# A change to a kernel

A Trainium2 kernel in raw Bass. Each change is traced through the code before it is run; then its result is given, and at the end why.

## The inputs

From the reference program:

~~~python
kernel_name = 'mk_adaln_ffn_d2_seqx_r8_a4fa26'
~~~

The reference program's inputs, by name, type and shape:

~~~text
x: float32 [4, 256, 128]
cond_1024: float32 [4, 128]
L0_cond_w_q: float32 [128, 128]
L0_cond_b_q: float32 [128]
L0_cond_w_k: float32 [128, 128]
L0_cond_b_k: float32 [128]
L0_cond_w_v: float32 [128, 128]
L0_cond_b_v: float32 [128]
L0_cond_w_o: float32 [128, 128]
L0_cond_b_o: float32 [128]
L0_cond_w_f1: float32 [128, 512]
L0_cond_b_f1: float32 [512]
L0_cond_w_f2: float32 [512, 128]
L0_cond_b_f2: float32 [128]
L0_cond_w_ada: float32 [128, 768]
L0_cond_b_ada: float32 [768]
L0_ffn_gate_w: float32 [64, 128]
L0_ffn_gate_bias: float32 [64]
L0_ffn_We_gate: float32 [64, 128, 64]
L0_ffn_We_up: float32 [64, 128, 64]
L0_ffn_We_down: float32 [64, 64, 128]
L0_ffn_Ws_gate: float32 [128, 64]
L0_ffn_Ws_up: float32 [128, 64]
L0_ffn_Ws_down: float32 [64, 128]
L1_cond_base_up: float32 [128, 128]
L1_cond_base_down: float32 [128, 128]
L1_cond_ln_gamma: float32 [128]
L1_cond_ln_beta: float32 [128]
L1_cond_W1: float32 [128, 128]
L1_cond_bias1: float32 [128]
L1_cond_W2: float32 [128, 4096]
L1_cond_bias2: float32 [4096]
L1_ffn_w_gate: float32 [384, 128]
L1_ffn_w_up: float32 [384, 128]
L1_ffn_w_down: float32 [128, 384]
~~~

## The kernel

This version passes the check below. Parts that the changes do not touch are left out, as marked.

~~~python
import math
from contextlib import ExitStack
import numpy as np
import concourse.bass as bass
from concourse import mybir
F32 = mybir.dt.float32
F32R = mybir.dt.float32r
I32 = mybir.dt.int32
ALU = mybir.AluOpType
ACT = mybir.ActivationFunctionType
X = mybir.AxisListType.X
EPS = 1e-7
# ... lines 13 to 20 left out
BIG = 1e30
def program(nc, a, out, cw_dram):
    x_d = a["x"].rearrange("b s d -> (b s) d")
    B, S, D = a["x"].shape
    TOK = B * S
    P = 128
    NT = TOK // P
# ... lines 28 to 30 left out
    FF = a["L0_cond_w_f1"].shape[1]
    KF = FF // P
    NE = a["L0_ffn_gate_w"].shape[0]
    NG = 8
    EG = NE // NG
# ... lines 36 to 41 left out
    HALF = 512
    PAIRS = NE // 2
    RING = 4
    WS = 4
    LAG = 3
    AHEAD = 2
    ctx = ExitStack()
    with ctx:
# ... lines 50 to 52 left out
        def sem(name):
            if name not in sems:
                sems[name] = ctx.enter_context(nc.semaphore(name))
            return sems[name]
        PS = ctx.enter_context(nc.psum_tensor("PS", [P, 8, HALF], F32))
        ident = sb("ident", [P, P])
# ... lines 59 to 70 left out
        w_f1 = sb("w_f1", [P, FF])
        b_f1 = sb("b_f1", [P, FF])
        w_f2 = sb("w_f2", [P, KF, D])
        b_f2 = sb("b_f2", [P, D])
        gate_w = sb("gate_w", [NE, D])
        gate_wT = sb("gate_wT", [P, NE])
        gate_b = sb("gate_b", [P, NE])
        ws_gate = sb("ws_gate", [P, 64])
        ws_up = sb("ws_up", [P, 64])
# ... lines 80 to 84 left out
        bias1 = sb("bias1", [P, 1])
# ... lines 86 to 89 left out
        q_w = sb("q_w", [P, 9, P])
        q_wT = sb("q_wT", [P, 9, P])
# ... lines 92 to 95 left out
        uT = sb("uT", [P, TOK])
        xT = sb("xT", [P, TOK])
        SQ = sb("SQ", [P, 3 * NT * D])
        qkv = sb("qkv", [P, 3, NT, D])
        BIG1 = sb("BIG1", [P, 2, NT * NH * 4 * HD])
        BIG2 = sb("BIG2", [P, NT * NH * 32])
        pexp = sb("pexp", [P, 4, 2 * HALF])
# ... lines 103 to 112 left out
        f1 = BIG1[:, 0, :].rearrange("p (t n) -> p t n", t=NT)
        f1T = BIG1[:, 1, :].rearrange("p (k n) -> p k n", k=KF)
        ringw = BIG1[:, 0, 0:RING * 3 * P].rearrange("p (s k n) -> p s k n", s=RING, k=3)
        ringc = BIG1[:, 1, :].rearrange("p (s n) -> p s n", s=RING)
        sil = SQ[:, 0:2 * HALF].rearrange("p (s n) -> p s n", s=2)
        tb = SQ[:, 2 * HALF:4 * HALF].rearrange("p (s n) -> p s n", s=2)
        hb = SQ[:, 4 * HALF:6 * HALF].rearrange("p (s n) -> p s n", s=2)
        hsplit = qkT[:, :, :, :, :].rearrange("p a b g n -> p (a b g n)")\
            .rearrange("p (s c n) -> p s c n", s=4, c=2)
        hTs = sb("hTs", [P, 2, TOK], F32R)
        wsplit = sb("wsplit", [P, WS, 3, 2, P], F32R)
# ... lines 124 to 129 stand in the diff
        cT = sb("cT", [P, B])
        hcT = sb("hcT", [P, B])
        nhf = nh[:, :, :].rearrange("p a n -> p (a n)")
        low = nhf[:, 0:HALF].rearrange("p (k b r) -> p k b r", k=4, b=B)
        lowT = nhf[:, HALF:2 * HALF].rearrange("p (k n) -> p k n", k=4)
        oaf = o_acc[:, :, :, :].rearrange("p t h c -> p (t h c)")
        down_e = oaf[:, 0:HALF].rearrange("p (b n) -> p b n", b=B)
        up_e = oaf[:, HALF:2 * HALF].rearrange("p (b n) -> p b n", b=B)
        gateF = BIG1[:, 0, 0:MI * TOK].rearrange("p (m n) -> p m n", m=MI)
        upF = BIG1[:, 1, 0:MI * TOK].rearrange("p (m n) -> p m n", m=MI)
        sgF = SQ[:, :].rearrange("p (m n) -> p m n", m=MI)
        g2F = qkv[:, :, :, :].rearrange("p a t d -> p a (t d)")
# ... lines 142 to 162 left out
        def pair_weights(sp, j, e0):
            for k, name in ((0, "L0_ffn_We_gate"), (1, "L0_ffn_We_up")):
                sp.dma_start(ringw[:, j, k, :].rearrange("p (e f) -> p e f", e=2),
                             a[name][bass.ds(e0, 2)].rearrange("e h f -> h e f")).then_inc(sem(f"w_loaded{j}"), 16)
            sp.dma_start(ringw[:, j, 2, :],
                         a["L0_ffn_We_down"][bass.ds(e0, 2)].rearrange("e f h -> (e f) h"))\
                .then_inc(sem(f"w_loaded{j}"), 16)
# ... lines 170 to 175 left out
        def _(sp):
# ... lines 177 to 186 left out
            for i, k in enumerate("qkv"):
# ... lines 188 to 190 left out
            sp.dma_start(bias1[:, :], a["L1_cond_bias1"].rearrange("(n a) -> n a", a=1),
# ... lines 192 to 196 left out
            load(q_w[:, 0:3, :], a["L1_ffn_w_up"].rearrange("(m p) i -> p m i", p=P), "ld_qw")
            load(q_w[:, 3:6, :], a["L1_ffn_w_gate"].rearrange("(m p) i -> p m i", p=P), "ld_qw")
            load(q_w[:, 6:9, :], a["L1_ffn_w_down"].rearrange("p (m i) -> p m i", m=3), "ld_qw")
            load(w_o[:, :], a["L0_cond_w_o"], "ld_o")
            load(b_o[:, :], row("L0_cond_b_o").to_broadcast([P, D]), "ld_o")
            load(w_f1[:, :], a["L0_cond_w_f1"], "ld_f1")
            load(b_f1[:, :], row("L0_cond_b_f1").to_broadcast([P, FF]), "ld_f1")
            load(w_f2[:, :, :], a["L0_cond_w_f2"].rearrange("(k p) n -> p k n", p=P), "ld_f2")
            load(b_f2[:, :], row("L0_cond_b_f2").to_broadcast([P, D]), "ld_f2")
            load(gate_b[:, :], row("L0_ffn_gate_bias").to_broadcast([P, NE]), "ld_gb")
            load(ws_gate[:, :], a["L0_ffn_Ws_gate"], "ld_sh")
            load(ws_up[:, :], a["L0_ffn_Ws_up"], "ld_sh")
            load(ws_down[:, :], a["L0_ffn_Ws_down"], "ld_sh")
            sp.wait_ge(sem("values_mm"), B * NH // 4)
            load(w2, a["L1_cond_W2"], "ld_w2")
            sp.wait_ge(sem("f2_mm"), 2)
            for j in range(RING):
                pair_weights(sp, j, 2 * j)
            sp.wait_ge(sem("cwT_ready"), 1)
            sp.dma_start(cw_dram, cwT[:, :]).then_inc(sem("cw_stored"), 16)
# ... lines 217 to 219 left out
            with sp.Fori(0, PAIRS // RING - 1) as it:
                for j in range(RING):
                    sp.wait_ge(sem("w_split"), RING * it + j + 1)
# ... lines 223 to 231 left out
        def _(pool):
            G = nc.gpsimd
            G.memset(ident[:, :], 0.0).then_inc(sem("pool_a"), 1)
# ... lines 235 to 238 left out
            G.affine_select(out=ident[:, :], in_=ident[:, :], compare_op=ALU.not_equal, fill=1.0, base=0,
# ... lines 240 to 248 left out
            for k in range(3):
                w = q_w[:, 3 * k:3 * k + 3, :].rearrange("p m (b c) -> p (m b) c", c=BLK)
                r = q_r[:, 12 * k:12 * k + 12].unsqueeze(2).to_broadcast([P, 12, BLK])
                s = q_s[:, 12 * k:12 * k + 12].unsqueeze(2).to_broadcast([P, 12, BLK])
                G.tensor_tensor(w, w, r, ALU.mult).then_inc(sem("wq_a"), 1)
                pool.wait_ge(sem("wq_a"), 3 * k + 1)
                G.tensor_scalar(w, w, ROUND, ROUND, ALU.add, ALU.subtract).then_inc(sem("wq_a"), 1)
                pool.wait_ge(sem("wq_a"), 3 * k + 2)
                G.tensor_tensor(w, w, s, ALU.mult).then_inc(sem("wq_a"), 1)
                pool.wait_ge(sem("wq_a"), 3 * k + 3)
            pool.wait_ge(sem("ar_ready"), 1)
            G.memset(low, 0.0).then_inc(sem("low_zero"), 1)
            def mixed(r, par, j, wait_slot=True):
# ... lines 262 to 264 left out
                G.tensor_tensor(hb[:, par, :], tb[:, par, :], ringc[:, j, par * HALF:(par + 1) * HALF], ALU.mult)\
                    .then_inc(sem("h_done"), 1)
            def expert_pair(it, j, peeled=False):
                pool.wait_ge(sem(f"mix_loaded{j}"), 32 * (it + 1))
                for par in range(2):
                    mixed(2 * (RING * it + j) + par, par, j, wait_slot=not (peeled and j == 0))
# ... lines 271 to 277 left out
        def _(pe):
            T = nc.tensor
# ... lines 280 to 282 left out
            for t in range(NT):
                m = T.transpose(PS[:, 6 + t // 4, (t % 4) * P:(t % 4 + 1) * P], xt[:, t, :], ident[:, :])
# ... lines 285 to 287 left out
            T.transpose(PS[:, 5, 0:B], cond[:, :], ident[0:B, 0:B]).then_inc(sem("condT_mm"), 1)
# ... lines 289 to 291 left out
            def modulation(b, c0, n, bank, col):
                T.matmul(PS[:, bank, col:col + n], condT[:, b:b + 1].to_broadcast([P, P]),
                         w_ada[:, c0:c0 + n], start=True, stop=False)
                return T.matmul(PS[:, bank, col:col + n], ones[0:1, :], b_ada[:, c0:c0 + n], start=False, stop=True)
# ... lines 296 to 300 left out
            T.transpose(PS[:, 5, 0:P], base_up[:, :], ident[:, :])
            T.transpose(PS[:, 5, P:P + NE], gate_w[:, :], ident[0:NE, 0:NE]).then_inc(sem("bup_mm"), 1)
            def transposed(src, ready, n, done):
                pe.wait_ge(sem(ready), n + 1)
                for t in range(4 * n, 4 * n + 4):
                    m = T.transpose(PS[:, n, (t % 4) * P:(t % 4 + 1) * P], src[:, t, :], ident[:, :])
                m.then_inc(sem(done), 1)
# ... lines 308 to 311 left out
            for t in range(NT):
# ... lines 313 to 316 left out
                T.matmul(PS[:, 2 + t % 2, 0:3 * D], uT[:, t * P:(t + 1) * P],
# ... lines 318 to 324 left out
            def qk_transposes(b):
                for i in range(TB):
                    for k, src in ((0, qs), (1, ks)):
# ... lines 328 to 331 left out
                        for g in range(4):
                            m = T.transpose(PS[:, 4, g * P:(g + 1) * P],
                                            src[:, b * TB + i, 4 * g:4 * g + 4, :, :]
                                            .rearrange("p h c d -> p (h c d)"), ident[:, :])
                        m.then_inc(sem("qkT_mm"), 1)
            NU = NH // 2
            def scores(n):
# ... lines 339 to 343 left out
                for kt in range(TB):
                    for j in range(2):
                        r0 = 32 * (2 * pr + j)
                        m = T.matmul(PS[:, 2 * (n % 2) + j, kt * S:(kt + 1) * S],
# ... lines 348 to 350 left out
            def values(grp):
# ... lines 352 to 356 left out
                for kt in range(TB):
                    for j in range(4):
                        m = T.matmul(PS[32 * j:32 * j + 32, 5 + grp % 2, 0:S],
# ... lines 360 to 363 left out
            def o_transposes(grp):
# ... lines 365 to 367 left out
                for i in range(TB):
                    m = T.transpose(PS[:, 7, (grp % 2) * S + i * P:(grp % 2) * S + (i + 1) * P],
                                    oT_sb[:, grp % 2, i * P:(i + 1) * P], ident[:, :])
# ... lines 371 to 387 left out
                transposed(u, "oh_ready", n, "ohT_mm")
            pe.wait_ge(sem("ld_o"), 32)
            for t in range(NT):
                if t % 4 == 0:
                    pe.wait_ge(sem("ohT_ready"), t // 4 + 1)
                m = T.matmul(PS[:, 2 + t // 4, (t % 4) * P:(t % 4 + 1) * P], uT[:, t * P:(t + 1) * P], w_o[:, :],
# ... lines 394 to 431 stand in the diff
                for r in range(R):
                    m = T.matmul(PS[:, 5, :].rearrange("p (k b r) -> p k b r", k=4, b=B)[:, k, :, r],
                                 w2v[:, k, :, r], hcT[:, :], start=True, stop=True)
            m.then_inc(sem("low_mm"), 1)
            pe.wait_ge(sem("low_ready"), 1)
            for k in range(4):
                m = T.transpose(PS[:, 6, k * P:(k + 1) * P], low[:, k, :, :].rearrange("p b r -> p (b r)"),
                                ident[:, :])
            m.then_inc(sem("lowT_mm"), 1)
            pe.wait_ge(sem("lowT_ready"), 1)
            for b in range(B):
                r0 = 32 * b
                T.matmul(PS[:, 4 + b, 0:P], lowT[r0:r0 + R, 2, :], lowT[r0:r0 + R, 3, :], start=True, stop=True)
# ... lines 445 to 455 stand in the diff
                if t % 4 == 0:
                    pe.wait_ge(sem("hT_ready"), t // 4 + 1)
# ... lines 458 to 472 stand in the diff
                                 skip_group_check=skip)
                return m
            def gate_up(q, par, j, first=False):
                x = hTs[:, :, par * HALF:(par + 1) * HALF]
                pe.wait_ge(sem("silu_done"), q - 1)
                three_pass(PS[:, par, :], wsplit[:, j, 0, :, :], x, P, True, True).then_inc(sem("gate_mm"), 1)
                pe.wait_ge(sem("t_done"), q - 1)
                three_pass(PS[:, 2 + par, :], wsplit[:, j, 1, :, :], x, P, True, True).then_inc(sem("up_mm"), 1)
            def down(q, slot, par, j, stop=False):
                pe.wait_ge(sem("lo_done"), q - 1)
# ... lines 483 to 497 stand in the diff
                if r % 2 == 0:
                    pe.wait_ge(sem("w_split"), r // 2 + 1)
                gate_up(r + 2, r % 2, r // 2 % WS)
            with pe.Fori(0, UNITS // STEP - 1) as it:
                for k in range(STEP):
                    if (k + LAG) % 2 == 0:
                        pe.wait_ge(sem("w_split"), STEP // 2 * it + (k + LAG) // 2 + 1)
                    gate_up(STEP * it + k + LAG + 2, (k + LAG) % 2, (k + LAG) // 2 % WS)
                    down(STEP * it + k + 2, k % 4, k % 2, k // 2 % WS)
            for k in range(STEP):
                r = UNITS - STEP + k
                if k + LAG < STEP:
                    if (k + LAG) % 2 == 0:
                        pe.wait_ge(sem("w_split"), (r + LAG) // 2 + 1)
# ... lines 512 to 514 left out
            for b in range(B):
                m = T.matmul(PS[:, b // 2, (b % 2) * S:(b % 2 + 1) * S], down_e[:, b, :], x1T[:, b * S:(b + 1) * S],
# ... lines 517 to 519 left out
            for b in range(B):
                if b % 2 == 0:
                    pe.wait_ge(sem("mid_ready"), b // 2 + 1)
                m = T.matmul(PS[:, 2 + b // 2, (b % 2) * S:(b % 2 + 1) * S], up_e[:, b, :],
# ... lines 524 to 526 left out
            for t in range(NT):
                m = T.transpose(PS[:, 4 + t // 4, (t % 4) * P:(t % 4 + 1) * P], x1T[:, t * P:(t + 1) * P], ident[:, :])
                if t % 4 == 3:
                    m.then_inc(sem("x1tok_mm"), 1)
            def spread_max(i):
                pe.wait_ge(sem("pmax_ready"), i + 1)
                T.matmul(PS[:, 7, (i % 4) * P:(i % 4 + 1) * P], gmx[:, i:i + 1].to_broadcast([P, P]), ident[:, :],
                         start=True, stop=True).then_inc(sem("max_mm"), 1)
            spread_max(0)
            for n in range(2 * MI):
# ... lines 537 to 540 left out
                T.matmul(PS[:, n, :], q_wT[:, 3 + n // 2, :], cq[:, n % 2 * HALF:(n % 2 + 1) * HALF],
                         start=True, stop=True).then_inc(sem("g_mm"), 1)
            for n in range(2 * MI):
                pe.wait_ge(sem("g_copied"), n + 1)
                T.matmul(PS[:, n, :], q_wT[:, n // 2, :], cq[:, n % 2 * HALF:(n % 2 + 1) * HALF],
# ... lines 546 to 550 left out
            for m in range(MI):
                pe.wait_ge(sem("oq_ready"), m + 1)
                for t in range(NT):
                    mm = T.matmul(PS[:, t // 4, (t % 4) * P:(t % 4 + 1) * P], gateF[:, m, t * P:(t + 1) * P],
                                  q_wT[:, 6 + m, :], start=(m == 0 and t % 4 == 0), stop=(m == MI - 1), skip_group_check=True)
# ... lines 556 to 558 left out
        def _(act):
            A = nc.scalar
            def copy_out(dst, bank, mm, value, done):
                act.wait_ge(sem(mm), value)
                A.activation(dst, PS[:, bank, :], ACT.Copy).then_inc(sem(done), 1)
            for n in range(2):
                copy_out(xT[:, n * HALF:(n + 1) * HALF], 6 + n, "xT_mm", n + 1, "xT_ready")
            act.wait_ge(sem("condT_mm"), 1)
            A.activation(condT[:, :], PS[:, 5, 0:B], ACT.Copy).then_inc(sem("condT_ready"), 1)
            act.wait_ge(sem("ld_x"), 16)
            A.activation(SQ[:, 0:TOK], flat(xt), ACT.Square).then_inc(sem("sqx_ready"), 1)
            act.wait_ge(sem("ada_mm"), 1)
            A.activation(ada[:, :, 0:2 * D], PS[:, 2:4, :].rearrange("p a (b n) -> p (a b) n", b=2), ACT.Copy)\
                .then_inc(sem("ada_ready"), 1)
            act.wait_ge(sem("bup_mm"), 1)
            A.activation(base_upT[:, :], PS[:, 5, 0:P], ACT.Copy).then_inc(sem("bup_ready"), 1)
            A.activation(gate_wT[:, :], PS[:, 5, P:P + NE], ACT.Copy).then_inc(sem("bup_ready"), 1)
# ... lines 576 to 581 stand in the diff
                act.wait_ge(sem(f"u{k + 1}_ready"), 2)
                A.activation(SQ[:, 0:TOK], flat(u), ACT.Square).then_inc(sem("squ_ready"), 1)
            norm_parts(0)
            for n in range(2):
                copy_out(uT[:, n * HALF:(n + 1) * HALF], n, "u1T_mm", n + 1, "u1T_ready")
            normed(0)
            for n in range(2):
                for k in range(3):
# ... lines 590 to 592 left out
                    A.activation(SQ[:, (k * NT + 4 * n) * D:(k * NT + 4 * n + 4) * D],
                                 qkv[:, k, 4 * n:4 * n + 4, :].rearrange("p t d -> p (t d)"), ACT.Square)\
                        .then_inc(sem("sqh_ready"), 1)
            for b in range(B):
                act.wait_ge(sem("ada2_mm"), b + 1)
                A.activation(ada[:, b, 2 * D:6 * D], PS[:, 4 + b, :], ACT.Copy).then_inc(sem("ada2_ready"), 1)
            for n in range(B * NH // 2):
                act.wait_ge(sem("scores_mm"), n + 1)
                if n >= 4:
                    act.wait_ge(sem("values_mm"), (n - 4) // 2 + 1)
                A.activation(pexp[:, n % 4, :], PS[:, 2 * (n % 2):2 * (n % 2) + 2, :].rearrange("p a n -> p (a n)"),
                             ACT.Exp, scale=1.0 / math.sqrt(HD)).then_inc(sem("exp_done"), 1)
            act.wait_ge(sem("on_ready"), 1)
            A.activation(SQ[:, 0:TOK], flat(ar), ACT.Square).then_inc(sem("sqo_ready"), 1)
            def projected(k):
                act.wait_ge(sem("ar_ready"), k + 1)
# ... lines 609 to 618 stand in the diff
            norm_parts(1)
            for n in range(2):
                copy_out(uT[:, n * HALF:(n + 1) * HALF], n, "u2T_mm", n + 1, "u2T_ready")
            normed(1)
            for t in range(NT):
                act.wait_ge(sem("f1T_mm"), t + 1)
                A.activation(f1T[:, :, t * P:(t + 1) * P], PS[:, t % 2, :].rearrange("p (k n) -> p k n", k=KF),
                             ACT.Copy).then_inc(sem("f1T_ready"), 1)
                if t == 0:
                    act.wait_ge(sem("nu_read"), 2)
                if t >= 2:
# ... lines 630 to 658 stand in the diff
            def high(r, par, slot, wait_slot=True):
                act.wait_ge(sem("h_done"), r + 1)
# ... lines 661 to 671 stand in the diff
                act.wait_ge(sem("t_done"), r + 1)
                silu(r + 2, par, P)
            def split_high(p, nj, turn, wait_slot=True):
                act.wait_ge(sem(f"w_loaded{nj}"), 48 * turn)
                if wait_slot:
                    act.wait_ge(sem("down_mm"), 2 * p)
                A.activation(wsplit[:, nj, :, 0, :], ringw[:, nj, :, :], ACT.Copy).then_inc(sem("w_high"), 1)
            def expert_units(it, first=False, last=False):
                for k in range(STEP):
# ... lines 681 to 684 left out
                    if k % 2 == 1 and not (last and j >= RING - AHEAD):
                        split_high(RING * it + j, (j + AHEAD) % RING, it + 1 + (j + AHEAD) // RING,
# ... lines 687 to 693 left out
            for n in range(2):
                act.wait_ge(sem("mid_mm"), n + 1)
                A.activation(midT[:, n * HALF:(n + 1) * HALF], PS[:, n, :], ACT.Gelu).then_inc(sem("mid_ready"), 1)
            for n in range(2):
                act.wait_ge(sem("x1tok_mm"), n + 1)
                A.activation(flat(x1tok)[:, n * HALF:(n + 1) * HALF], PS[:, 4 + n, :], ACT.Copy)\
                    .then_inc(sem("x1tok_ready"), 1)
            def rounded(dst, src, i):
                return A.activation(dst, src, ACT.Identity, bias=magic[:, 0:1], scale=qsc[:, i, 1:2])
            act.wait_ge(sem("qsc_ready"), 1)
            rounded(cq[:, HALF:TOK], cF[:, HALF:TOK], 0).then_inc(sem("cr_ready"), 1)
            for n in range(2 * MI):
                act.wait_ge(sem("g_mm"), n + 1)
                A.activation(gateF[:, n // 2, n % 2 * HALF:(n % 2 + 1) * HALF], PS[:, n, :], ACT.Copy)\
                    .then_inc(sem("g_copied"), 1)
            def up_copy(m):
                act.wait_ge(sem("u_mm"), 2 * m + 2)
                A.activation(upF[:, m, :], PS[:, 2 * m:2 * m + 2, :].rearrange("p a n -> p (a n)"), ACT.Copy)\
                    .then_inc(sem("u_copied"), 1)
            def sigmoid(m):
# ... lines 714 to 716 left out
                A.activation(sgF[:, m, :], gateF[:, m, :], ACT.Sigmoid, scale=qsc[:, 1, 2:3])\
                    .then_inc(sem("sig_ready"), 1)
            A.activation(sig_round[:, :], magic[:, :], ACT.Sigmoid).then_inc(sem("sig_table"), 1)
# ... lines 720 to 729 left out
            for m in range(MI):
                rounded(upF[:, m, :], upF[:, m, :], 2).then_inc(sem("ur_ready"), 1)
                act.wait_ge(sem("ur_ready"), m + 1)
                A.activation(upF[:, m, :], upF[:, m, :], ACT.Identity, bias=magic_neg[:, 0:1])\
# ... lines 734 to 737 left out
            act.wait_ge(sem("qsc_ready"), 5)
            for m in range(1, MI):
                rounded(sgF[:, m, :], sgF[:, m, :], 4).then_inc(sem("or_ready"), 1)
        @block.vector
        def _(dve):
            V = nc.vector
            steps = [0]
# ... lines 745 to 750 stand in the diff
                dve.wait_ge(sem(name), value)
            def rsqrt(y, s, t):
                step(V.tensor_scalar(y.bitcast(I32), s.bitcast(I32), -0.5, RSQRT_GUESS, ALU.mult, ALU.add))
                for _ in range(3):
                    step(V.tensor_tensor(t, y, y, ALU.mult))
                    step(V.scalar_tensor_tensor(t, t, -0.5, s, ALU.mult, ALU.mult))
# ... lines 757 to 761 left out
            def hyper_norm(k, src, shift, scale1):
# ... lines 763 to 765 left out
                tell(V.tensor_tensor(xc[:, :, :], src[:, :, :], over_d(s[:, 1, :]), ALU.subtract),
                     "xc_ready", k + 1)
                dve.wait_ge(sem("sqx_ready"), k + 1)
                step(V.tensor_reduce(s[:, 0, :], SQ[:, 0:TOK].rearrange("p (t d) -> p t d", t=NT), X, ALU.add))
# ... lines 770 to 784 left out
                step(V.tensor_reduce(s[:, 2, :], SQ[:, TOK:2 * TOK].rearrange("p (t d) -> p t d", t=NT), X, ALU.add))
                dve.wait_ge(sem("ln_ready"), k + 1)
                step(V.scalar_tensor_tensor(s[:, 10, :], s[:, 10, :], 0.5, s[:, 4, :], ALU.mult, ALU.mult))
                step(V.tensor_tensor(s[:, 12, :], s[:, 12, :], s[:, 10, :], ALU.subtract))
# ... lines 789 to 798 left out
                for n in range(2):
                    b = slice(2 * n, 2 * n + 2)
                    tell(V.tensor_tensor(by_batch(u)[:, b], by_batch(u)[:, b], ada_of(shift)[:, b], ALU.add),
                         f"u{k + 1}_ready", n + 1)
            def norm_clamp(k):
                dve.wait_ge(sem("squ_ready"), k + 1)
                tell(V.tensor_reduce(st[:, 15, :], SQ[:, 0:TOK].rearrange("p (t d) -> p t d", t=NT), X, ALU.add),
# ... lines 806 to 810 left out
            step(V.tensor_reduce(q_s[:, :], q_w[:, :, :].rearrange("p m (b c) -> p (m b) c", c=BLK), X, ALU.max,
# ... lines 812 to 819 left out
            for n in range(2):
                tiles = slice(HT * n, HT * n + HT)
                for t in range(HT * n, HT * n + HT):
                    dve.wait_ge(sem("qkv_mm"), t + 1)
                    V.scalar_tensor_tensor(qkv[:, :, t, :], PS[:, 2 + t % 2, 0:3 * D]
# ... lines 825 to 831 left out
                for k in range(3):
                    step(V.tensor_reduce(sq[:, k * W:(k + 1) * W],
                                         SQ[:, (k * NT + HT * n) * D:(k * NT + HT * n + HT) * D]
# ... lines 835 to 844 left out
                for k in range(2):
                    f = inv[:, k * W:(k + 1) * W].unsqueeze(2).to_broadcast([P, W, HD])
                    v = qkv[:, k, tiles, :].rearrange("p t (h d) -> p (t h) d", d=HD)
# ... lines 848 to 853 left out
                    tell(V.tensor_tensor(lo.bitcast(F32R), vv, hi, ALU.subtract), "qks_ready", 2 * n + k + 1)
                f = inv[:, 2 * W:3 * W].unsqueeze(2).to_broadcast([P, W, HD])
                v = qkv[:, 2, tiles, :].rearrange("p t (h d) -> p (t h) d", d=HD)
# ... lines 857 to 882 left out
            step(V.tensor_scalar(c_cond[:, :], cond[:, :], cst[:, 1:2], None, ALU.subtract))
# ... lines 884 to 913 left out
            step(V.tensor_reduce(n2, SQ[:, 0:TOK].rearrange("p (n d) -> p n d", d=HD), X, ALU.add))
# ... lines 915 to 917 left out
            for n in range(2):
                h = slice(n * TH // 2, (n + 1) * TH // 2)
# ... lines 920 to 926 left out
            def project(mm, bias, load_sem, factor):
                dve.wait_ge(sem(load_sem), 32)
                for t in range(NT):
                    if t % 4 == 0:
                        dve.wait_ge(sem(mm), t // 4 + 1)
                    ins = V.scalar_tensor_tensor(ar[:, t, :], PS[:, 2 + t // 4, (t % 4) * P:(t % 4 + 1) * P],
                                                 factor[:, t:t + 1], bias[:, :], ALU.mult, ALU.add)
                    if t < NT - 1:
                        ins.then_inc(sem("dve_p"), 1)
                return ins
            def low_bias():
                dve.wait_ge(sem("low_mm"), 1)
                dve.wait_ge(sem("low_zero"), 1)
                dve.wait_ge(sem("ld_b2"), 32)
                tell(V.tensor_tensor(low[:, :, :, 0:R],
                                     PS[:, 5, :].rearrange("p (k b r) -> p k b r", k=4, b=B)[:, :, :, 0:R],
                                     bias2[:, :, :].unsqueeze(2).to_broadcast([P, 4, B, R]), ALU.add), "low_ready", 1)
            def effective():
                dve.wait_ge(sem("eff_mm"), 1)
                dve.wait_ge(sem("bup_ready"), 2)
                V.tensor_tensor(down_e[:, :, :], PS[:, 4:8, 0:P],
                                base_down[:, :].unsqueeze(1).to_broadcast([P, B, D]), ALU.add)\
                    .then_inc(sem("eff_ready"), 1)
                V.tensor_tensor(up_e[:, :, :], PS[:, 4:8, P:2 * P],
                                base_upT[:, :].unsqueeze(1).to_broadcast([P, B, D]), ALU.add)\
                    .then_inc(sem("eff_ready"), 1)
            def gyro(k, src, gate, dst):
                s = st
                dve.wait_ge(sem("dve_p"), (NT - 1) * (k + 1))
# ... lines 956 to 963 stand in the diff
                step(V.tensor_reduce(s[:, 18, :], SQ[:, 0:TOK].rearrange("p (t d) -> p t d", t=NT), X, ALU.add))
                clamp_factor(s[:, 19, :], s[:, 18, :], s[:, 16, :])
                dve.wait_ge(sem("sqar_ready"), 2 * k + 2)
                step(V.tensor_reduce(s[:, 20, :], SQ[:, TOK:2 * TOK].rearrange("p (t d) -> p t d", t=NT), X, ALU.add))
                step(V.tensor_tensor(s[:, 21, :], s[:, 19, :], s[:, 19, :], ALU.mult))
                step(V.tensor_tensor(s[:, 21, :], s[:, 21, :], s[:, 20, :], ALU.mult))
# ... lines 970 to 983 left out
                step(V.tensor_scalar(s[:, 28, :], s[:, 0, :], -1.0, 1.0, ALU.mult, ALU.add))
                step(V.tensor_tensor(s[:, 28, :], s[:, 28, :], s[:, 22, :], ALU.mult))
                step(V.tensor_tensor(s[:, 28, :], s[:, 28, :], s[:, 25, :], ALU.mult))
                step(V.tensor_tensor(s[:, 27, :], s[:, 27, :], s[:, 25, :], ALU.mult))
                step(V.tensor_tensor(tmp[:, :, :], src[:, :, :], over_d(s[:, 27, :]), ALU.mult))
                step(V.tensor_tensor(wv[:, :, :], wv[:, :, :], over_d(s[:, 28, :]), ALU.mult))
# ... lines 990 to 996 stand in the diff
                dve.wait_ge(sem("f1_mm"), t + 1)
                V.scalar_tensor_tensor(f1[:, t, :], PS[:, 4 + t % 4, :], st[:, 14, t:t + 1], b_f1[:, :],
                                       ALU.mult, ALU.add).then_inc(sem("f1_raw"), 1)
            dve.wait_ge(sem("sqf_ready"), NT)
            clamp_factor(st[:, 14, :], st[:, 40, :], st[:, 16, :])
            tell(project("f2_mm", b_f2, "ld_f2", st[:, 14, :]), "ar_ready", 2)
            dve.wait_ge(sem("ar_ready"), 2)
            dve.wait_ge(sem("dve_p"), 2 * (NT - 1))
            V.memset(st[:, 41, :], 0.0).then_inc(sem("f2_raw"), 2)
            gyro(1, x1, G2, hmoe)
# ... lines 1007 to 1055 stand in the diff
            step(V.tensor_scalar(st[:, 30, :], st[:, 30, :], 1e-20, None, ALU.add))
            step(V.reciprocal(st[:, 31, :], st[:, 30, :]))
            step(V.tensor_tensor(rest, rest, over_d(st[:, 31, :], NT, NE), ALU.mult))
            V.tensor_scalar(tmp[:, :, 0:NE], rest, ROUTE_SCALE, None, ALU.mult).then_inc(sem("cw_ready"), 1)
            def product(q, par, m, dst, done):
                dve.wait_ge(sem("up_mm"), q + 1)
                dve.wait_ge(sem("silu_done"), q + 1)
                V.tensor_tensor(dst[0:m, par, :], sil[0:m, par, :], PS[0:m, 2 + par, :], ALU.mult)\
# ... lines 1064 to 1076 stand in the diff
            V.memset(st[:, 42, :], 0.0).then_inc(sem("t_done"), 2)
            def product_routed(r, par, wait_slot=True):
                if wait_slot:
                    dve.wait_ge(sem("h_done"), r - 1)
                product(r + 2, par, P, tb, "t_done")
            def low_part(r, par, slot):
                dve.wait_ge(sem("hi_done"), r + 1)
                V.tensor_tensor(hsplit[:, slot, 1, :], hb[:, par, :], hsplit[:, slot, 0, :].bitcast(F32),
                                ALU.subtract).then_inc(sem("lo_done"), 1)
            UNITS = 2 * PAIRS
            STEP = 8
            def split_low(p, j):
                dve.wait_ge(sem("w_high"), p + 1)
                V.tensor_tensor(wsplit[:, j, :, 1, :], ringw[:, j, :, :], wsplit[:, j, :, 0, :].bitcast(F32),
                                ALU.subtract).then_inc(sem("w_split"), 1)
            def expert_units(it, first=False, last=False):
                for k in range(STEP):
# ... lines 1094 to 1097 left out
                    if k % 2 == 1 and not (last and j >= RING - AHEAD):
                        split_low(RING * it + j + AHEAD, (j + AHEAD) % RING)
# ... lines 1100 to 1106 left out
            for n in range(2):
                dve.wait_ge(sem("down_mm"), NUQ)
                h = slice(n * HALF, (n + 1) * HALF)
                tell(V.tensor_tensor(x1T[:, h], xT[:, h], PS[:, 4 + n, :], ALU.add), "x1T_ready", n + 1)
            for n in range(2):
                dve.wait_ge(sem("ad_mm"), n + 1)
                h = slice(n * HALF, (n + 1) * HALF)
# ... lines 1114 to 1132 left out
            def integers(dst, src):
                return V.tensor_scalar(dst, src, ROUND, None, ALU.subtract)
            for n in range(2):
                step(absmax(pmax[:, 0, n:n + 1], cF[:, n * HALF:(n + 1) * HALF]))
            maxima(0, 2)
            scales(0)
            round_own(cq[:, 0:HALF], cF[:, 0:HALF], 0)
            integers(cq[:, 0:HALF], cq[:, 0:HALF]).then_inc(sem("cq_ready"), 1)
            dve.wait_ge(sem("cr_ready"), 1)
            integers(cq[:, HALF:TOK], cq[:, HALF:TOK]).then_inc(sem("cq_ready"), 1)
            guard(1, qsc[:, 0, 0:1])
            step(V.tensor_copy(qsc[:, 2, 3:4], qsc[:, 1, 3:4]))
            for n in range(2 * MI):
                dve.wait_ge(sem("g_copied"), n + 1)
                ins = absmax(pmax[:, 1, n:n + 1], gateF[:, n // 2, n % 2 * HALF:(n % 2 + 1) * HALF])
                step(ins)
# ... lines 1149 to 1156 left out
            def gated(m):
                dve.wait_ge(sem("sig_ready"), m + 1)
                step(V.tensor_scalar(sgF[:, m, :], sgF[:, m, :], 192.0, 192.0 + 65535.0 / 65536.0, ALU.add, ALU.min))
                step(V.scalar_tensor_tensor(g2F[:, m, :], sgF[:, m, :], 192.0, gateF[:, m, :],
                                            ALU.subtract, ALU.mult))
# ... lines 1162 to 1180 left out
            for m in range(MI):
# ... lines 1182 to 1184 left out
                step(V.scalar_tensor_tensor(sgF[:, m, :], g2F[:, m, :], ROUND, upF[:, m, :], ALU.subtract, ALU.mult))
# ... lines 1186 to 1194 left out
            for n in range(2):
                dve.wait_ge(sem("ffn_mm"), n + 1)
                h = slice(n * HALF, (n + 1) * HALF)
# ... lines 1198 to 1217 left out
~~~

## The check

Each version is built for the chip and then run in the instruction-level simulator with its race detector on. The run must end, and the outputs must be finite and agree with the reference within bounds. A version can fail by a data race, a semaphore race, a deadlock, NaN or inf, wrong values, a read of memory that it has not written, or a refusal by the build. The simulator fills memory that was never written with NaN and refuses most reads of bytes that still belong to an earlier tile. The race detector takes semaphore waits and drains, with what follows from them, as order. Queue order serves between TensorE's matmuls and transposes, except in the row-tile case below; on another engine it does not order a compute instruction's write after an earlier compute instruction's read, whatever the distance. It also counts as data races, when nothing orders them, two engines on one PSUM bank and 32-partition quadrant, reads included; two matmuls from different row tiles of one tiling mode into one bank and quadrant; and two Pool instructions in which different Q7 cores both read or both write the same 16 partitions, the cores being counted from each operand's start partition. A wait on an engine's compute instruction covers its earlier compute instructions. Most reads of SBUF or PSUM bytes last written under another tensor's name are refused, padding included.

## Change 1, to the kernel above

~~~diff
--- before.py
+++ after.py
@@ -124,6 +124,7 @@
         hmoe = u
         hT = uT
         cwT = ada[0:NE, :, :].rearrange("p b n -> p (b n)")[:, 0:TOK]
+        RT = qkv[:, :, :, :].rearrange("p a t d -> p (a t d)")
         c_cond = sb("c_cond", [B, D])
         csq = sb("csq", [B, D])
         cst = sb("cst", [B, 16])
@@ -394,38 +395,17 @@
                              start=True, stop=True)
                 if t % 4 == 3:
                     m.then_inc(sem("wo_mm"), 1)
-            for n in range(2):
-                transposed(u, "u2_ready", n, "u2T_mm")
-            pe.wait_ge(sem("ld_f1"), 32)
-            for t in range(NT):
-                if t % 4 == 0:
-                    pe.wait_ge(sem("u2T_ready"), t // 4 + 1)
-                if t >= 4:
-                    pe.wait_ge(sem("f1_raw"), t - 3)
-                T.matmul(PS[:, 4 + t % 4, :], uT[:, t * P:(t + 1) * P], w_f1[:, :], start=True, stop=True)\
-                    .then_inc(sem("f1_mm"), 1)
-            for t in range(NT):
-                pe.wait_ge(sem("f1_raw"), t + 1)
-                if t >= 2:
-                    pe.wait_ge(sem("f1T_ready"), t - 1)
-                for k in range(KF):
-                    m = T.transpose(PS[:, t % 2, k * P:(k + 1) * P], f1[:, t, k * P:(k + 1) * P], ident[:, :])
-                m.then_inc(sem("f1T_mm"), 1)
-            pe.wait_ge(sem("ld_f2"), 32)
-            for t in range(NT):
-                pe.wait_ge(sem("f1T_ready"), t + 1)
-                for k in range(KF):
-                    m = T.matmul(PS[:, 2 + t // 4, (t % 4) * P:(t % 4 + 1) * P], f1T[:, k, t * P:(t + 1) * P],
-                                 w_f2[:, k, :], start=(k == 0), stop=(k == KF - 1))
-                if t % 4 == 3:
-                    m.then_inc(sem("f2_mm"), 1)
-            pe.wait_ge(sem("f1_raw"), NT)
             pe.wait_ge(sem("ccond_ready"), 1)
             T.transpose(PS[:, 4, 0:B], c_cond[:, :], ident[0:B, 0:B]).then_inc(sem("cT_mm"), 1)
             pe.wait_ge(sem("cT_ready"), 1)
             pe.wait_ge(sem("ld_w1"), 32)
             T.matmul(PS[:, 4, 16:16 + B], w1[:, :], cT[:, :], start=True, stop=True).then_inc(sem("hc_mm"), 1)
+            pe.wait_ge(sem("wq_a"), 9)
+            for i in range(9):
+                m = T.transpose(PS[:, 5 + i // 4, (i % 4) * P:(i % 4 + 1) * P], q_w[:, i, :], ident[:, :])
+            m.then_inc(sem("wqT_mm"), 1)
             pe.wait_ge(sem("hcT_ready"), 1)
+            pe.wait_ge(sem("wqT_ready"), 1)
             pe.wait_ge(sem("ld_w2"), 16)
             w2v = w2.rearrange("p (k d r) -> p k d r", k=4, r=R)
             for k in range(4):
@@ -445,11 +425,32 @@
                 m = T.matmul(PS[:, 4 + b, P:2 * P], lowT[r0:r0 + R, 1, :], lowT[r0:r0 + R, 0, :],
                              start=True, stop=True)
             m.then_inc(sem("eff_mm"), 1)
-            pe.wait_ge(sem("wq_a"), 9)
+            for n in range(2):
+                transposed(u, "u2_ready", n, "u2T_mm")
+            pe.wait_ge(sem("ld_f1"), 32)
             pe.wait_ge(sem("eff_ready"), 2)
-            for i in range(9):
-                m = T.transpose(PS[:, 5 + i // 4, (i % 4) * P:(i % 4 + 1) * P], q_w[:, i, :], ident[:, :])
-            m.then_inc(sem("wqT_mm"), 1)
+            for t in range(NT):
+                if t % 4 == 0:
+                    pe.wait_ge(sem("u2T_ready"), t // 4 + 1)
+                if t >= 4:
+                    pe.wait_ge(sem("f1_raw"), t - 3)
+                T.matmul(PS[:, 4 + t % 4, :], uT[:, t * P:(t + 1) * P], w_f1[:, :], start=True, stop=True)\
+                    .then_inc(sem("f1_mm"), 1)
+            for t in range(NT):
+                pe.wait_ge(sem("f1_raw"), t + 1)
+                if t >= 2:
+                    pe.wait_ge(sem("f1T_ready"), t - 1)
+                for k in range(KF):
+                    m = T.transpose(PS[:, t % 2, k * P:(k + 1) * P], f1[:, t, k * P:(k + 1) * P], ident[:, :])
+                m.then_inc(sem("f1T_mm"), 1)
+            pe.wait_ge(sem("ld_f2"), 32)
+            for t in range(NT):
+                pe.wait_ge(sem("f1T_ready"), t + 1)
+                for k in range(KF):
+                    m = T.matmul(PS[:, 2 + t // 4, (t % 4) * P:(t % 4 + 1) * P], f1T[:, k, t * P:(t + 1) * P],
+                                 w_f2[:, k, :], start=(k == 0), stop=(k == KF - 1))
+                if t % 4 == 3:
+                    m.then_inc(sem("f2_mm"), 1)
             for n in range(2):
                 transposed(hmoe, "h0_ready", n, "hT_mm")
             for t in range(NT):
@@ -458,15 +459,19 @@
                 m = T.matmul(PS[:, 4, t * NE:(t + 1) * NE], hT[:, t * P:(t + 1) * P], gate_wT[:, :],
                              start=True, stop=True)
             m.then_inc(sem("route_mm"), 1)
-            pe.wait_ge(sem("wqT_ready"), 1)
+            pe.wait_ge(sem("f2_raw"), 2)
+            pe.wait_ge(sem("ld_sh"), 48)
+            for par in range(2):
+                tok = slice(par * HALF, (par + 1) * HALF)
+                T.matmul(PS[0:64, par, :], ws_gate[:, :], hT[:, tok], start=True, stop=True).then_inc(sem("gate_mm"), 1)
+                T.matmul(PS[0:64, 2 + par, :], ws_up[:, :], hT[:, tok], start=True, stop=True)\
+                    .then_inc(sem("up_mm"), 1)
             pe.wait_ge(sem("cw_ready"), 1)
             for t in range(NT):
                 m = T.transpose(PS[0:NE, 6 + t // 4, (t % 4) * P:(t % 4 + 1) * P],
                                 tmp[:, :, 0:NE][:, t, :], ident[:, :])
             m.then_inc(sem("cwT_mm"), 1)
-            pe.wait_ge(sem("f2_raw"), 2)
             pe.wait_ge(sem("logits_read"), 1)
-            pe.wait_ge(sem("ld_sh"), 48)
             def three_pass(dst, w, x, n, start, stop, skip=False):
                 for i, (cw_, cx) in enumerate(((0, 0), (0, 1), (1, 0))):
                     m = T.matmul(dst, w[:, cw_, 0:n], x[:, cx, :], start=(start and i == 0), stop=(stop and i == 2),
@@ -483,15 +488,10 @@
                 three_pass(PS[:, 4 + par, :], wsplit[:, j, 2, :, :], hsplit[:, slot, :, :], P, False, stop, True)\
                     .then_inc(sem("down_mm"), 1)
             for par in range(2):
-                tok = slice(par * HALF, (par + 1) * HALF)
-                T.matmul(PS[0:64, par, :], ws_gate[:, :], hT[:, tok], start=True, stop=True).then_inc(sem("gate_mm"), 1)
-                T.matmul(PS[0:64, 2 + par, :], ws_up[:, :], hT[:, tok], start=True, stop=True)\
-                    .then_inc(sem("up_mm"), 1)
-            for par in range(2):
                 pe.wait_ge(sem("shared_done"), par + 1)
                 T.matmul(PS[:, 4 + par, :], ws_down[:, :], hb[0:64, par, :], start=True, stop=False,
                          skip_group_check=True).then_inc(sem("down_mm"), 1)
-            pe.wait_ge(sem("hTs_ready"), 4)
+            pe.wait_ge(sem("hTs_low"), 2)
             UNITS = 2 * PAIRS
             STEP = 8
             for r in range(LAG):
@@ -576,6 +576,10 @@
             def norm_parts(k):
                 act.wait_ge(sem("xc_ready"), k + 1)
                 A.activation(SQ[:, TOK:2 * TOK], flat(xc), ACT.Square).then_inc(sem("sqc_ready"), 1)
+                if k == 1:
+                    act.wait_ge(sem("lowT_mm"), 1)
+                    A.activation(lowT[:, :, :].rearrange("p k n -> p (k n)"), PS[:, 6, :], ACT.Copy)\
+                        .then_inc(sem("lowT_ready"), 1)
                 act.wait_ge(sem("ratio_ready"), k + 1)
                 A.activation(st[:, 10, :], st[:, 9, :], ACT.Ln).then_inc(sem("ln_ready"), 1)
             def normed(k):
@@ -609,10 +613,19 @@
                 A.activation(SQ[:, 0:TOK], flat(ar), ACT.Square).then_inc(sem("sqar_ready"), 1)
                 act.wait_ge(sem("wv_ready"), k + 1)
                 A.activation(SQ[:, TOK:2 * TOK], flat(wv), ACT.Square).then_inc(sem("sqar_ready"), 1)
+                if k == 0:
+                    act.wait_ge(sem("wqT_mm"), 1)
+                    A.activation(q_wT[:, :, :].rearrange("p k n -> p (k n)"),
+                                 PS[:, 5:8, :].rearrange("p a n -> p (a n)")[:, 0:9 * P], ACT.Copy)\
+                        .then_inc(sem("wqT_ready"), 1)
                 act.wait_ge(sem("na_ready"), k + 1)
                 A.activation(st[:, 24, :], st[:, 23, :], ACT.Tanh).then_inc(sem("tanh_ready"), 1)
             for n in range(2):
                 copy_out(uT[:, n * HALF:(n + 1) * HALF], n, "ohT_mm", n + 1, "ohT_ready")
+            act.wait_ge(sem("cT_mm"), 1)
+            A.activation(cT[:, :], PS[:, 4, 0:B], ACT.Copy).then_inc(sem("cT_ready"), 1)
+            act.wait_ge(sem("hc_mm"), 1)
+            A.activation(hcT[:, :], PS[:, 4, 16:16 + B], ACT.Gelu, bias=bias1[:, 0:1]).then_inc(sem("hcT_ready"), 1)
             projected(0)
             act.wait_ge(sem("x1_ready"), 1)
             A.activation(SQ[:, 0:TOK], flat(x1), ACT.Square).then_inc(sem("sqx_ready"), 1)
@@ -630,29 +643,18 @@
                     act.wait_ge(sem("sqf_ready"), t - 1)
                 A.activation(SQ[:, TOK + t % 2 * FF:TOK + (t % 2 + 1) * FF], f1[:, t, :], ACT.Square, accum_out=st[:, 40, t:t + 1])\
                     .then_inc(sem("sqf_ready"), 1)
-            act.wait_ge(sem("cT_mm"), 1)
-            A.activation(cT[:, :], PS[:, 4, 0:B], ACT.Copy).then_inc(sem("cT_ready"), 1)
-            act.wait_ge(sem("hc_mm"), 1)
-            A.activation(hcT[:, :], PS[:, 4, 16:16 + B], ACT.Gelu, bias=bias1[:, 0:1]).then_inc(sem("hcT_ready"), 1)
             projected(1)
-            act.wait_ge(sem("lowT_mm"), 1)
-            A.activation(lowT[:, :, :].rearrange("p k n -> p (k n)"), PS[:, 6, :], ACT.Copy)\
-                .then_inc(sem("lowT_ready"), 1)
-            act.wait_ge(sem("wqT_mm"), 1)
-            A.activation(q_wT[:, :, :].rearrange("p k n -> p (k n)"),
-                         PS[:, 5:8, :].rearrange("p a n -> p (a n)")[:, 0:9 * P], ACT.Copy)\
-                .then_inc(sem("wqT_ready"), 1)
+            for j in range(AHEAD):
+                act.wait_ge(sem(f"w_loaded{j}"), 48)
+                A.activation(wsplit[:, j, :, 0, :], ringw[:, j, :, :], ACT.Copy).then_inc(sem("w_high"), 1)
             for n in range(2):
                 copy_out(hT[:, n * HALF:(n + 1) * HALF], n, "hT_mm", n + 1, "hT_ready")
+            act.wait_ge(sem("route_mm"), 1)
+            A.activation(RT[:, 0:NT * NE], PS[:, 4, :], ACT.Sigmoid).then_inc(sem("logits_read"), 1)
             for n in range(2):
                 act.wait_ge(sem("hT_ready"), n + 1)
                 A.activation(hTs[:, 0, n * HALF:(n + 1) * HALF], hT[:, n * HALF:(n + 1) * HALF], ACT.Copy)\
-                    .then_inc(sem("hTs_ready"), 1)
-            act.wait_ge(sem("route_mm"), 1)
-            A.activation(SQ[:, 0:NT * NE], PS[:, 4, :], ACT.Sigmoid).then_inc(sem("logits_read"), 1)
-            act.wait_ge(sem("cwT_mm"), 1)
-            A.activation(cwT[:, :], PS[0:NE, 6:8, :].rearrange("p a n -> p (a n)"), ACT.Copy)\
-                .then_inc(sem("cwT_ready"), 1)
+                    .then_inc(sem("hTs_high"), 1)
             def silu(q, par, m):
                 act.wait_ge(sem("gate_mm"), q + 1)
                 A.activation(sil[0:m, par, :], PS[0:m, par, :], ACT.Silu).then_inc(sem("silu_done"), 1)
@@ -661,11 +663,11 @@
                 if wait_slot:
                     act.wait_ge(sem("down_mm"), r - 1)
                 A.activation(hsplit[:, slot, 0, :], hb[:, par, :], ACT.Copy).then_inc(sem("hi_done"), 1)
-            for j in range(AHEAD):
-                act.wait_ge(sem(f"w_loaded{j}"), 48)
-                A.activation(wsplit[:, j, :, 0, :], ringw[:, j, :, :], ACT.Copy).then_inc(sem("w_high"), 1)
             silu(0, 0, 64)
             silu(1, 1, 64)
+            act.wait_ge(sem("cwT_mm"), 1)
+            A.activation(cwT[:, :], PS[0:NE, 6:8, :].rearrange("p a n -> p (a n)"), ACT.Copy)\
+                .then_inc(sem("cwT_ready"), 1)
             UNITS = 2 * PAIRS
             STEP = 8
             def silu_routed(r, par):
@@ -745,6 +747,11 @@
             def step(ins):
                 steps[0] += 1
                 ins.then_inc(sem("dve_step"), 1)
+                dve.wait_ge(sem("dve_step"), steps[0])
+            def go(ins):
+                steps[0] += 1
+                ins.then_inc(sem("dve_step"), 1)
+            def settle():
                 dve.wait_ge(sem("dve_step"), steps[0])
             def tell(ins, name, value):
                 ins.then_inc(sem(name), 1)
@@ -956,8 +963,6 @@
                 if k == 0:
                     dve.wait_ge(sem("ada2_ready"), B)
                 tell(V.tensor_tensor(by_batch(wv), by_batch(ar), ada_of(gate), ALU.mult), "wv_ready", k + 1)
-                if k == 1:
-                    low_bias()
                 step(V.tensor_tensor(tmp[:, :, :], src[:, :, :], wv[:, :, :], ALU.mult))
                 step(V.tensor_reduce(s[:, 17, :], tmp[:, :, :], X, ALU.add))
                 dve.wait_ge(sem("sqar_ready"), 2 * k + 1)
@@ -990,7 +995,9 @@
             tell(project("wo_mm", b_o, "ld_o", st[:, 14, :]), "ar_ready", 1)
             gyro(0, xt, G1, x1)
             tell(V.tensor_tensor(x1[:, :, :], tmp[:, :, :], wv[:, :, :], ALU.add), "x1_ready", 1)
+            low_bias()
             hyper_norm(1, x1, SH2, SC2)
+            effective()
             norm_clamp(1)
             dve.wait_ge(sem("ld_f1"), 32)
             for t in range(NT):
@@ -1007,49 +1014,56 @@
             for n in range(2):
                 h = slice(4 * n, 4 * n + 4)
                 tell(V.tensor_tensor(hmoe[:, h, :], tmp[:, h, :], wv[:, h, :], ALU.add), "h0_ready", n + 1)
-            effective()
+            for j in range(AHEAD):
+                dve.wait_ge(sem("w_high"), j + 1)
+                V.tensor_tensor(wsplit[:, j, :, 1, :], ringw[:, j, :, :], wsplit[:, j, :, 0, :].bitcast(F32),
+                                ALU.subtract).then_inc(sem("w_split"), 1)
             dve.wait_ge(sem("logits_read"), 1)
             dve.wait_ge(sem("ld_gb"), 16)
             NTE = NT * NE
-            prob = SQ[:, 0:NTE]
-            biased = SQ[:, NTE:2 * NTE]
+            prob = RT[:, 0:NTE]
+            biased = RT[:, NTE:2 * NTE]
             step(V.tensor_tensor(biased.rearrange("p (t e) -> p t e", t=NT), prob.rearrange("p (t e) -> p t e", t=NT),
                                  gate_b[:, :].unsqueeze(1).to_broadcast([P, NT, NE]), ALU.add))
             G8 = NT * NG
             grp = biased.rearrange("p (g e) -> p g e", e=EG)
-            a1 = SQ[:, 2 * NTE:2 * NTE + G8 * 4].rearrange("p (g e) -> p g e", e=4)
-            b1 = SQ[:, 3 * NTE:3 * NTE + G8 * 4].rearrange("p (g e) -> p g e", e=4)
-            step(V.tensor_tensor(a1, grp[:, :, 0:4], grp[:, :, 4:8], ALU.max))
+            a1 = RT[:, 2 * NTE:2 * NTE + G8 * 4].rearrange("p (g e) -> p g e", e=4)
+            b1 = RT[:, 3 * NTE:3 * NTE + G8 * 4].rearrange("p (g e) -> p g e", e=4)
+            go(V.tensor_tensor(a1, grp[:, :, 0:4], grp[:, :, 4:8], ALU.max))
             step(V.tensor_tensor(b1, grp[:, :, 0:4], grp[:, :, 4:8], ALU.min))
             for w in (2, 1):
-                t1 = SQ[:, 4 * NTE:4 * NTE + G8 * w].rearrange("p (g e) -> p g e", e=w)
-                step(V.tensor_tensor(t1, a1[:, :, 0:w], a1[:, :, w:2 * w], ALU.min))
+                t1 = RT[:, 4 * NTE:4 * NTE + G8 * w].rearrange("p (g e) -> p g e", e=w)
+                go(V.tensor_tensor(t1, a1[:, :, 0:w], a1[:, :, w:2 * w], ALU.min))
+                go(V.tensor_tensor(b1[:, :, 0:w], b1[:, :, 0:w], b1[:, :, w:2 * w], ALU.max))
                 step(V.tensor_tensor(a1[:, :, 0:w], a1[:, :, 0:w], a1[:, :, w:2 * w], ALU.max))
-                step(V.tensor_tensor(b1[:, :, 0:w], b1[:, :, 0:w], b1[:, :, w:2 * w], ALU.max))
                 step(V.tensor_tensor(b1[:, :, 0:w], b1[:, :, 0:w], t1, ALU.max))
             GW = NG + TOPK - TOPG
-            gs = SQ[:, 5 * NTE:5 * NTE + NT * GW].rearrange("p (t g) -> p t g", t=NT)
-            gr = SQ[:, 5 * NTE + 128:5 * NTE + 128 + NT * GW].rearrange("p (t g) -> p t g", t=NT)
-            m8 = SQ[:, 5 * NTE + 256:5 * NTE + 256 + NT * 8].rearrange("p (t g) -> p t g", t=NT)
+            gs = RT[:, 5 * NTE:5 * NTE + NT * GW].rearrange("p (t g) -> p t g", t=NT)
+            gr = RT[:, 5 * NTE + 128:5 * NTE + 128 + NT * GW].rearrange("p (t g) -> p t g", t=NT)
+            m8 = RT[:, 5 * NTE + 256:5 * NTE + 256 + NT * 8].rearrange("p (t g) -> p t g", t=NT)
             step(V.memset(gs, -BIG))
             step(V.tensor_tensor(gs[:, :, 0:NG], a1[:, :, 0].rearrange("p (t g) -> p t g", t=NT),
                                  b1[:, :, 0].rearrange("p (t g) -> p t g", t=NT), ALU.add))
             for t in range(NT):
-                step(V.max(m8[:, t, :], gs[:, t, 0:NG]))
+                go(V.max(m8[:, t, :], gs[:, t, 0:NG]))
+            settle()
             step(V.memset(m8[:, :, TOPG:8], -BIG))
             for t in range(NT):
-                step(V.match_replace(gr[:, t, :], m8[:, t, :], gs[:, t, :], 2 * BIG))
+                go(V.match_replace(gr[:, t, :], m8[:, t, :], gs[:, t, :], 2 * BIG))
+            settle()
             step(V.tensor_tensor(gr, gr, gs, ALU.is_equal))
             step(V.tensor_scalar(gr, gr, -BIG, None, ALU.mult))
             step(V.tensor_tensor(biased.rearrange("p (t g e) -> p t g e", t=NT, g=NG),
                                  biased.rearrange("p (t g e) -> p t g e", t=NT, g=NG),
                                  gr[:, :, 0:NG].unsqueeze(3).to_broadcast([P, NT, NG, EG]), ALU.add))
             cand = biased.rearrange("p (t e) -> p t e", t=NT)
-            rest = SQ[:, 2 * NTE:3 * NTE].rearrange("p (t e) -> p t e", t=NT)
-            for t in range(NT):
-                step(V.max(m8[:, t, :], cand[:, t, :]))
-            for t in range(NT):
-                step(V.match_replace(rest[:, t, :], m8[:, t, :], cand[:, t, :], 2 * BIG))
+            rest = RT[:, 2 * NTE:3 * NTE].rearrange("p (t e) -> p t e", t=NT)
+            for t in range(NT):
+                go(V.max(m8[:, t, :], cand[:, t, :]))
+            settle()
+            for t in range(NT):
+                go(V.match_replace(rest[:, t, :], m8[:, t, :], cand[:, t, :], 2 * BIG))
+            settle()
             step(V.tensor_tensor(rest, rest, cand, ALU.not_equal))
             step(V.tensor_tensor(rest, rest, prob.rearrange("p (t e) -> p t e", t=NT), ALU.mult))
             step(V.tensor_reduce(st[:, 30, :], rest, X, ALU.add))
@@ -1064,13 +1078,9 @@
                     .then_inc(sem(done), 1)
             for n in range(2):
                 h = slice(n * HALF, (n + 1) * HALF)
-                dve.wait_ge(sem("hTs_ready"), n + 1)
+                dve.wait_ge(sem("hTs_high"), n + 1)
                 V.tensor_tensor(hTs[:, 1, h], hT[:, h], hTs[:, 0, h].bitcast(F32), ALU.subtract)\
-                    .then_inc(sem("hTs_ready"), 1)
-            for j in range(AHEAD):
-                dve.wait_ge(sem("w_high"), j + 1)
-                V.tensor_tensor(wsplit[:, j, :, 1, :], ringw[:, j, :, :], wsplit[:, j, :, 0, :].bitcast(F32),
-                                ALU.subtract).then_inc(sem("w_split"), 1)
+                    .then_inc(sem("hTs_low"), 1)
             for q in range(2):
                 product(q, q, 64, hb, "shared_done")
             dve.wait_ge(sem("shared_done"), 2)
~~~

### Trace

1. Hunks in the diff's order.
 - `RT` becomes a flat view of `qkv` (3072 floats per partition).
 - PE: the conditioning chain (`cT_mm`, `hc_mm`, `low_mm`, `lowT_mm`, `eff_mm`; banks 4-7) and the nine `q_w` transposes (banks 5-7) move ahead of the `u2` transposes, f1 and f2. `eff_ready` is now awaited before f1. `pe.wait_ge(sem("f1_raw"), NT)` goes.
 - PE: the shared gate/up matmuls (banks 0-3) move before the `cw_ready` transposes, with `f2_raw` and `ld_sh` ahead of them. The wait on `hTs_ready` becomes one on `hTs_low` at 2.
 - ACT: the lowT copy moves into `norm_parts(1)`, the wqT copy into `projected(0)`, and cT/hcT before `projected(0)`. The first two weight splits follow `projected(1)`. The sigmoid writes `RT`. The cwT copy follows the two silus.
 - DVE: `go` and `settle` are added, `low_bias` and `effective` move, two weight splits move, routing scratch goes from `SQ` to `RT`, and several `step` calls become `go`.

2. Does the early conditioning work hit PSUM banks still in use? The `wo` matmuls wait on `ohT_ready` (ACT), which waits on `ohT_mm` (PE), which waits on `oh_ready`. Earlier attention reads on ACT and DVE precede these increments. Bank 4 takes the `c_cond` transpose; `hc_mm` writes columns 16 up only after `cT_ready`. The nine transposes fill bank 5, bank 6 and columns 0-127 of bank 7, exactly the `0:9 * P` that ACT reads. The low matmuls into bank 5 wait for `wqT_ready`, bank 6 is copied before `lowT_ready`, and the eff matmuls into banks 4-7 follow that wait. Bank 5's DVE read is closed by `low_ready`.

3. Can the moved waits form a cycle? ACT gives `cT_ready` and `hcT_ready` before `projected(0)`. There it waits for `wqT_mm`, which needs `cT_ready`, `ld_w1` and `wq_a` at 9. Pool reaches 9 before its own wait on `ar_ready`. PE then makes `low_mm`; DVE meets it in `low_bias` after `x1_ready`. DVE proceeds to `xc_ready` 2, ACT reaches `lowT_mm`, and PE gets there from `low_ready`. `effective` waits for `eff_mm`, which follows `lowT_ready`. The u2 transposes do not need `eff_ready`. No cycle appears.

4. Do f1 and its successors keep their guards? f1 writes banks 4-7 after `eff_ready` 2. The removed `f1_raw` NT wait is replaced for bank 4's route matmuls by the f1 transpose loop, whose last trip t=7 waits for `f1_raw` 8. Closed.

5. Shared matmuls: banks 0 and 1 were last read by the hT copies, covered by PE's `hT_ready` 1 and 2 in the routing loop. Banks 2 and 3 were last read by DVE's second `project`, covered by `f2_raw` 2. The silus write `SQ[:, 0:1024]`; DVE's reductions over it in `gyro(1)` precede `h0_ready`, and `gate_mm` follows it through the hT chain. Routing no longer uses `SQ`, so the early silus do not overwrite it.

6. `hTs_low` 2 comes from DVE after its waits for `hTs_high` 1 and 2, so both halves are ready. The moved weight splits wait on `w_loaded{j}` at 48, then `w_high` j+1; SP starts these loads at `f2_mm` 2, already made by PE. The split counts remain 1 and 2.

7. `RT` bounds: NT = 8 and NE = 64 give NTE = 512. The last region, `m8`, starts at 2560 + 256 = 2816 and ends at 2880, inside 3072. ACT writes 0-511 before `logits_read`, and DVE writes the rest before reading it. Another view of `qkv`, `g2F`, is first written in `gated`, after the routing.

8. Now the `go` calls. First pair: `go` writes `a1` at RT 1024-1279 and `step` writes `b1` at 1536-1791; both only read `grp`. They do not conflict, and the wait in `step` covers both before the loop.

9. Loop trip w=2. `go(V.tensor_tensor(t1, a1[:, :, 0:w], a1[:, :, w:2 * w], ALU.min))` reads, for group 0, RT 1024-1027 and writes 2048-2049. Next, `go` on `b1` reads 1536-1539 and writes 1536-1537. Next, `step(V.tensor_tensor(a1[:, :, 0:w], a1[:, :, 0:w], a1[:, :, w:2 * w], ALU.max))` writes RT 1024-1025. Is anything placed between the first instruction's read of 1024-1025 and this write?

10. `go` only increments `dve_step`; it contains no `dve.wait_ge`. The wait inside `step` is issued after the `a1` write. If the count was c before the trip, the values c+1, c+2 and c+3 are produced before the first wait, for c+3. Neither a wait nor a drain lies between the read and the write. The check states that queue order on an engine other than TensorE does not order a write after an earlier read, whatever the distance, so the intervening `b1` instruction does not help. The Trainium skill's VectorE page says the pipeline flush after an op is a start-to-start gap and not a visibility fence. The removed code had a `step` on `t1`, whose wait closed this pair.

11. Trip w=1 repeats it: `t1` reads 1024 and 1025, and the write hits 1024. Its `b1` read of `t1` comes after the `step` wait, so that dependency is ordered. The defect is limited to the read-then-write on `a1`.

12. The other batches: eight `V.max` calls write separate `m8[:, t, :]`, then `settle` precedes the memset. Eight `match_replace` calls write separate `gr` rows, with `settle` before `is_equal`. The second max batch and the `rest` batch are likewise separated by `settle`. None has an unordered overlap.

13. Weighing: the moved PE chain and bank reuse close on their semaphores. The `a1` overwrite after the `t1` read has no ordering on any schedule and is executed in both trips. Numbers might still come out right, since DVE takes the ops in turn, but the race detector should report this pair. The forecast is a data race in the routing group reduction.

Verdict before the run: it fails with a data race (chance of passing: 5 in 100).

### Result

The version passed the check.

## Why change 1 passed

A near version failed with a semaphore race:

~~~text
SemaphoreRace: DVE (I-3020) waits for semaphore $204 hTs_ready >= 2, which can be met by Activation (I-1725) (incremented it to 2) and also by DVE (I-3018) (incremented it to 3): on hardware the wait may pass after either.
~~~

From that version to this one:

~~~diff
--- before.py
+++ after.py
@@ -492,5 +492,5 @@
                 T.matmul(PS[:, 4 + par, :], ws_down[:, :], hb[0:64, par, :], start=True, stop=False,
                          skip_group_check=True).then_inc(sem("down_mm"), 1)
-            pe.wait_ge(sem("hTs_ready"), 4)
+            pe.wait_ge(sem("hTs_low"), 2)
             UNITS = 2 * PAIRS
             STEP = 8
@@ -655,5 +655,5 @@
                 act.wait_ge(sem("hT_ready"), n + 1)
                 A.activation(hTs[:, 0, n * HALF:(n + 1) * HALF], hT[:, n * HALF:(n + 1) * HALF], ACT.Copy)\
-                    .then_inc(sem("hTs_ready"), 1)
+                    .then_inc(sem("hTs_high"), 1)
             def silu(q, par, m):
                 act.wait_ge(sem("gate_mm"), q + 1)
@@ -1079,7 +1079,7 @@
             for n in range(2):
                 h = slice(n * HALF, (n + 1) * HALF)
-                dve.wait_ge(sem("hTs_ready"), n + 1)
+                dve.wait_ge(sem("hTs_high"), n + 1)
                 V.tensor_tensor(hTs[:, 1, h], hT[:, h], hTs[:, 0, h].bitcast(F32), ALU.subtract)\
-                    .then_inc(sem("hTs_ready"), 1)
+                    .then_inc(sem("hTs_low"), 1)
             for q in range(2):
                 product(q, q, 64, hb, "shared_done")
~~~

The easiest break is the `hTs` handoff. Before the change, ACT issued both `hTs[:, 0, ...]` copies and then the sigmoid that increments `logits_read`. DVE waited on `logits_read` before its own `hTs` work, so both ACT increments of `hTs_ready` came before any DVE one.

The change puts the sigmoid before the copies and that cover is gone. With one semaphore, DVE's wait for 2 could be met by ACT's second increment or by ACT's first plus DVE's own. The message names this pair: Activation I-1725 to 2, DVE I-3018 to 3, wait I-3020. The rule comes from the message: a wait must not be one that an increment it did not count can meet in place of a counted one, where that increment is ordered neither after the wait nor after the increments it counted.

`.then_inc(sem("hTs_high"), 1)` now has only ACT behind it, and `.then_inc(sem("hTs_low"), 1)` only DVE. DVE waits for n + 1 on the first. PE's `pe.wait_ge(sem("hTs_low"), 2)` covers both halves, since each subtraction follows its high copy.

The early silus write `SQ`, which is safe because the routing scratch moved to `RT`. The moved conditioning work stays ordered by `wqT_ready`, `low_ready`, `lowT_ready` and `eff_ready`.

The run reports no race on the `a1` pair. No printed line says why.

On a chip. No chip run of this version is shown, and a pass in the simulator leaves that open.

The trace in hindsight. Step 10 decided the forecast. It took the `a1` read by `go(V.tensor_tensor(t1, ...))`, followed by the in-place `a1` write, as a certain report. The absence of a wait was counted correctly, and the check's wording supports the step, but the run contradicts its conclusion. Neither the printed code nor the result settles the reason.

The step's citation of the Trainium skill's VectorE page is true. The page says the next op waits for the pipe to empty, though one that is not held starts earlier, and its measured stale cases are reads after writes. Step 13's "the race detector should report this pair" was too strong.

Step 6 is true: it named DVE as the source of `hTs_low` and found both halves ready. It did not name ACT as the only source of `hTs_high` or ask why the one semaphore became two, although the moved sigmoid and the renamed `hTs_high` and `hTs_low` show that the old cover by `logits_read` was lost and replaced. The trace named no other fault.

To carry over. When a change moves a signalling instruction ahead of others on its engine, check whether its wait had been ordering increments of a semaphore shared by two engines, and whether each engine now has its own or the increments that a wait does not count are still ordered after the wait or after those it counts.
